# Row attention, spectral recurrence, triangle product and convolution over a pixel grid

A Trainium2 kernel in Tile, and a series of changes to it. Each change is traced through the code, then its result is given.

The layers `attention`, `recurrence`, `triangle` and `convolution` pass 128-channel images of 65,536 pixels through DRAM tiles such as `x1T`, `x2T` and `x3T`. In `recurrence` the image is cut into 64 blocks of 1,024 columns. The `order` tuple lists short steps, each with a lag that says how many passes behind the newest block it works, so several blocks are in flight at once. TensorE writes PSUM tiles under the tags `z`, `y` and `s`, while ScalarE and VectorE fill the `wide` and `thin` SBUF tiles. Tile derives the semaphores from reads, writes and slot reuse, and `pin` keeps the steps in the order of the code.

## The inputs

The reference program's inputs, by name, type and shape:

~~~text
x: float32 [1, 256, 256, 128]
L0_conv_ln_scale: float32 [128]
L0_conv_ln_bias: float32 [128]
L0_conv_Wq: float32 [128, 128]
L0_conv_Wk: float32 [128, 128]
L0_conv_Wv: float32 [128, 128]
L0_conv_Wb: float32 [128, 4]
L0_conv_Wg: float32 [128, 128]
L0_conv_Wo: float32 [128, 128]
L1_conv_Wf: float32 [128, 128]
L1_conv_bf: float32 [128]
L1_conv_Wi: float32 [128, 128]
L1_conv_bi: float32 [128]
L1_conv_Wd: float32 [128, 128]
L1_conv_bd: float32 [128]
L1_conv_A_real: float32 [64, 7, 7]
L1_conv_A_imag: float32 [64, 7, 7]
L1_conv_B_real: float32 [64, 7, 7]
L1_conv_B_imag: float32 [64, 7, 7]
L2_conv_ln_in_w: float32 [128]
L2_conv_ln_in_b: float32 [128]
L2_conv_p_in_w: float32 [256, 128]
L2_conv_g_in_w: float32 [256, 128]
L2_conv_ln_out_w: float32 [128]
L2_conv_ln_out_b: float32 [128]
L2_conv_p_out_w: float32 [128, 128]
L2_conv_g_out_w: float32 [128, 128]
L3_conv_kernel: float32 [3, 3, 128, 128]
L3_conv_bias: float32 [128]
L3_conv_W: float32 [128, 128]
~~~

## The kernel

This version passes the check below. Parts that the changes do not touch are left out, as marked.

~~~python
import math
from contextlib import ExitStack
import numpy as np
import concourse.bass as bass
from concourse import mybir
from concourse._compat import with_exitstack
F32 = mybir.dt.float32
AF = mybir.ActivationFunctionType
ALU = mybir.AluOpType
AX = mybir.AxisListType
PSUM = bass.MemoryType.PSUM
DRAM = bass.MemoryType.DRAM
NOSYNC = mybir.DependencyInfo(mybir.DependencyClass.NoSync, mybir.DependencyReason.DATA)
P = 128
N = 256
NPIX = N * N
NCH = NPIX // 512
NH, HD = 4, 32
KS = 7
HC = P // 2
LN_EPS = 1e-5
LN_EXP = "natural_log_exp_and_others"
EXP_TANH = "exp_and_others"
SIGMOID = "sigmoid_and_others"
class Kernel:
    def __init__(self, tc, ins, out):
        self.tc, self.nc, self.out = tc, tc.nc, out
        self.i = ins
        self.last = {}
    def pool(self, **k):
        return self.tc.tile_pool(reuse_waits="tile", **k)
    def chain(self, key, ins):
        prev = self.last.get(key)
        if prev is not None:
            self.tc.add_manual_dep(ins.ins, prev, NOSYNC, reason=key)
        self.last[key] = ins.ins.name
        return ins
    def act(self, out, in_, func, bias=0.0, scale=1.0, **kw):
        return self.nc.scalar.activation(out, in_, func, bias=bias, scale=scale, **kw)
    def table(self, name, key="table"):
        return self.chain(key, self.nc.scalar.preload_act_table_set(name))
    def mm(self, out, lhsT, rhs, start=True, stop=True):
        return self.nc.tensor.matmul(out, lhsT, rhs, start=start, stop=stop)
    def keep_busy(self, psum, n):
        t = psum.tile([P, P], F32, name="busy", tag="busy", bufs=1)
        for _ in range(n):
            self.tc.keep_in_program_order(self.mm(t, self.ident, self.cmat))
    def column(self, pool, src, name):
        t = pool.tile([src.shape[0], 1], F32, name=name)
        self.nc.sync.dma_start(t, src.rearrange("(c o) -> c o", o=1))
        return t
    def load(self, pool, src, name):
        t = pool.tile(list(src.shape), F32, name=name)
        self.nc.sync.dma_start(t, src)
        return t
    def group_affine(self, pool, psum, stats, group, tag, whole=False, shift=None, mv=None, busy=8):
# ... lines 57 to 60 left out
        pm = psum.tile([P, 2], F32, name=f"pm{tag}", tag="gn")
# ... lines 62 to 64 left out
        mg = pool.tile([P, 1], F32, name=f"mg{tag}")
        nc.vector.tensor_copy(mg, pm[:, 0:1])
        d = pool.tile([P, 1], F32, name=f"gd{tag}")
        nc.vector.tensor_sub(d, mv[:, 0:1], mg)
        v = pool.tile([P, 1], F32, name=f"gv{tag}")
        nc.vector.scalar_tensor_tensor(v, d, d, mv[:, 1:2], ALU.mult, ALU.add)
        pv = psum.tile([P, 2], F32, name=f"pv{tag}", tag="gn")
        pin(self.mm(pv[:, 0:1], group, v))
        self.keep_busy(psum, 3)
        sd = pool.tile([P, 1], F32, name=f"sd{tag}")
        self.chain("table", self.act(sd, pv[:, 0:1], AF.Sqrt, bias=self.eps))
        ab = pool.tile([P, 2], F32, name=f"ab{tag}")
# ... lines 77 to 81 left out
    def mean_variance(self, pool, stats, tag, shift):
        nc = self.nc
        mv = pool.tile([P, 2], F32, name=f"mv{tag}")
        if shift is None:
            e, e8 = self.early[tag]
            last, dd = (pool.tile([P, 2], F32, name=f"{n}{tag}") for n in ("ml", "md"))
# ... lines 88 to 92 left out
        else:
            nc.vector.tensor_reduce(mv, stats, AX.X, ALU.add)
            nc.vector.tensor_scalar_mul(mv, mv, 1.0 / NPIX)
            e = pool.tile([P, 2], F32, name=f"me{tag}")
# ... lines 97 to 100 left out
    def early_statistics(self, stats, tag):
        nc, pin = self.nc, self.tc.keep_in_program_order
        e, e8 = self.early[tag]
        pin(nc.vector.bn_aggr(e, stats[:, :NCH * 7 // 8]))
        pin(nc.vector.tensor_scalar_mul(e8, e, 0.875))
    def centering(self, pool, psum, ab, tag):
        lc = pool.tile([P, P], F32, name=f"lc{tag}")
        self.nc.vector.tensor_scalar_mul(lc, self.cmat, ab[:, 0:1])
        pc = psum.tile([P, 2], F32, name=f"pc{tag}", tag="gn")
        self.mm(pc[:, 0:1], self.cmat, ab[:, 1:2])
        cb = pool.tile([P, 1], F32, name=f"cb{tag}")
        self.nc.vector.tensor_copy(cb, pc[:, 0:1])
        return lc, cb
    def layer_norm(self, out, src, lc, cb, work, psum, key):
        nc = self.nc
        n = src.shape[-1]
        zc = psum.tile([P, n], F32, name="zc", tag="zc")
        self.mm(zc, lc, src)
        sq = work.tile([P, n], F32, name="sq", tag="sq")
        self.act(sq, zc, AF.Square, bias=cb)
        var = psum.tile([P, n], F32, name="var", tag="var")
        self.mm(var, self.omat, sq)
        rs = work.tile([P, n], F32, name="rs", tag="rs")
# ... lines 124 to 126 left out
    def constants(self, pool):
# ... lines 128 to 132 left out
        self.eps = pool.tile([P, 1], F32, name="eps")
        nc.vector.memset(self.eps, LN_EPS)
    def kernel_rows(self, sp, ps, HD_):
        nc, I = self.nc, self.i
        CG = HC // 4
        tu = self.load(sp, I["c_rows"], "tu")
        H, ka = [], []
        for n in range(2):
            k = sp.tile([3 * KS, HC, 32], F32, name=f"ka{n}")
# ... lines 142 to 144 left out
        def spectrum(g):
            n, g0 = divmod(2 * g, CG)
            if not g0:
                H.append(sp.tile([P, N, CG], F32, name="H", bufs=2))
            ph = ps.tile([P, 2, N], F32, name="ph", bufs=2)
            for j in range(2):
                for k in range(4):
                    pin(self.mm)(ph[32 * k:32 * k + 32, j], ka[n][:, CG * k + g0 + j, :], tu)
            pin(nc.scalar.copy)(H[n][:, :, g0:g0 + 2].rearrange("q u c -> q c u"), ph)
            if g0 + 2 == CG:
                for k in range(4):
                    nc.gpsimd.dma_start(HD_[n, :, k], H[n][32 * k:32 * k + 2 * KS])
        return spectrum
    def statistics(self, wp, weights, HD_, kept, src):
        nc, I = self.nc, self.i
        V = nc.vector
        x = I["x"].rearrange("b h w c -> (b h w) c")
        NM, KEPT = NPIX // 2048, len(kept)
        mv = wp.tile([P, 2], F32, name="mvx")
        with ExitStack() as c:
# ... lines 165 to 167 left out
            row = sp.tile([1, P], F32, name="row")
            nc.sync.dma_start(row, x[0:1])
            shc = self.column(sp, x[0:1].rearrange("o c -> (o c)"), "shc")
            ones = sp.tile([P, P], F32, name="ones0")
            V.memset(ones, 1.0)
            psh = ps.tile([P, 4, P], F32, name="psh", tag="ph", bufs=2)
            self.mm(psh[:, 0], ones[0:1], row)
            sh = sp.tile([P, P], F32, name="sh")
            V.tensor_copy(sh, psh[:, 0])
            acc = ps.tile([P, 512], F32, name="acc")
# ... lines 178 to 189 left out
            for n, m in enumerate(order):
                if m < KEPT:
                    xin = kept[m]
                else:
                    xin = io.tile([P, 2, 1024], F32, name="xin", bufs=3)
                nc.sync.dma_start(xin, src(m))
                for b in range(2):
                    xs = io.tile([P, 1024], F32, name="xs")
                    pin(V.tensor_tensor)(xs.rearrange("p (t c) -> p t c", t=8), xin[:, b].rearrange("p (t c) -> p t c", t=8),
                                    sh.unsqueeze(1).to_broadcast([P, 8, P]), ALU.subtract)
                    sq = io.tile([P, 1024], F32, name="sqx")
# ... lines 201 to 212 left out
            accs = sp.tile([P, 512], F32, name="accs")
            V.tensor_copy(accs, acc)
            sel = sp.tile([P, 2], F32, name="sel")
# ... lines 216 to 218 left out
            pm = ps.tile([P, 2], F32, name="pmx")
# ... lines 220 to 222 left out
            e = sp.tile([P, 1], F32, name="ex")
# ... lines 224 to 227 left out
    def attention_weights(self, wp):
        nc, tc, I = self.nc, self.tc, self.i
        def load(src, name):
            t = wp.tile(list(src.shape), F32, name=name)
            nc.scalar.dma_start(t, src)
            return t
        lns, lnb = (load(I["L0_conv_ln_" + n].rearrange("(c o) -> c o", o=1), "ln" + n[0]) for n in ("scale", "bias"))
        w, wb, raws = {}, {}, {nm: load(I["L0_conv_W" + nm], "raw" + nm) for nm in "qkvgb"}
        wo = {"f": load(I["L0_conv_Wo"], "wo"), "h": wp.tile([P, P], F32, name="woh")}
        m32 = load(self.i["c_block32"], "m32")
        yield
        with self.pool(name="awp", bufs=1, space=PSUM) as ps0:
            for nm, f in (("q", -1.0 / math.sqrt(HD)), ("k", 1.0), ("v", 1.0), ("g", 1.0), ("b", -1.0)):
                raw = raws[nm]
                m = raw.shape[1]
                pb = ps0.tile([P, 2], F32, name="pb" + nm, tag="gn")
                self.mm(pb[:m, 0:1], raw, lnb)
                wb[nm] = wp.tile([m, 1], F32, name="wb" + nm)
                nc.vector.tensor_scalar_mul(wb[nm], pb[:m, 0:1], 0.5 if nm == "g" else f)
                w[nm] = wp.tile([P, m], F32, name="w" + nm)
# ... lines 248 to 254 left out
        w["32"] = wp.tile([P, 32], F32, name="wb32")
# ... lines 256 to 258 left out
    def later_weights(self, pool):
        nc, I = self.nc, self.i
        W = self.weights = {}
# ... lines 262 to 264 left out
        W["ev"] = pool.tile([P, 2 * N], F32, name="ev")
# ... lines 266 to 271 left out
        W["bv"] = self.column(pool, I["L3_conv_bias"], "bv")
    def row_transforms(self, t, HD_, b):
        for n in range(2):
            for r in range(2):
                o = 64 * n + 32 * r
                for j in range(2):
                    self.nc.sync.dma_start(t[o:o + 2 * KS, j].rearrange("q (k c) -> q k c", k=4),
                                           HD_[n, :, :, b * 4 + r + 2 * j, :])
        return t
    def attention(self, wp, later, xT, x1T, znT, biasD, HD_, stats1, shift1):
        nc, tc, I = self.nc, self.tc, self.i
        V = nc.vector
        x = I["x"].rearrange("b h w c -> (b h w) c")
        NM = NPIX // 2048
        src = lambda m: x[m * 2048:(m + 1) * 2048].rearrange("(b p t) c -> p b (t c)", b=2, t=8)
        with ExitStack() as c:
            bias = wp.tile([P, 2, NH, N], F32, name="bias")
            first = tuple(wp.tile([P, 1024], F32, name=n) for n in ("zn0", "xr0"))
            c1 = c.enter_context(ExitStack())
            kp = c1.enter_context(self.pool(name="kp", bufs=1))
            kept = [kp.tile([P, 2, 1024], F32, name=f"kept{m}") for m in range(7)]
# ... lines 293 to 306 left out
            m32 = work.tile([P, 32], F32, name="mean32", bufs=1)
            V.memset(m32, 1.0 / P)
            spread = work.tile([P, P], F32, name="spread", bufs=1)
# ... lines 310 to 314 left out
            wide = lambda name: ps.tile([P, 1024], F32, name=name, tag="w")
            row = lambda name: ps.tile([P, 512], F32, name=name, tag="r", bufs=2)
            def load(m):
                if m < NM and m not in xin:
                    xin[m] = io.tile([P, 2, 1024], F32, name="xin")
                    nc.sync.dma_start(xin[m], src(m))
            def turn(m):
# ... lines 322 to 324 left out
                xo[m] = io.tile([P, 2, P, 8], F32, name="xo")
# ... lines 326 to 331 left out
            def centre(m, b):
# ... lines 333 to 337 left out
                zs[m, b] = work.tile([P, 1024], F32, name="zs")
                ts(zs[m, b], zc, cb)
                sq[m, b] = work.tile([P, 1024], F32, name="sq")
                act(sq[m, b], zs[m, b], AF.Square)
            def variance(m):
# ... lines 343 to 345 left out
                rs[m] = work.tile([P, 512], F32, name="rs")
                act(rs[m], var, AF.Ln, bias=self.eps)
                act(rs[m], rs[m], AF.Exp, scale=-0.5)
            def normalise(m):
                zn[m] = io.tile([P, 2048], F32, name="zn")
# ... lines 351 to 358 left out
            def pair_bias(m):
# ... lines 360 to 364 left out
                bi = io.tile([P, 512], F32, name="bi")
# ... lines 366 to 375 left out
            for m in range(NM):
# ... lines 377 to 384 left out
                elif m == 12:
                    self.first_rows = self.row_transforms(later.tile([P, 2, HC], F32, name="hs0"), HD_, 0)
# ... lines 387 to 403 left out
    def bounded(self, wp, raws, w, wb, m32):
        nc, tc = self.nc, self.tc
        V = nc.vector
        with ExitStack() as c:
            sp = c.enter_context(self.pool(name="bd", bufs=1))
            ps = c.enter_context(self.pool(name="bdp", bufs=2, space=PSUM))
            wide = sp.tile([P, P], F32, name="wide")
            V.tensor_copy(wide.rearrange("c (h d) -> c h d", h=NH), w["b"].unsqueeze(2).to_broadcast([P, NH, HD]))
            bcol = {}
            sums = sp.tile([P, 8], F32, name="sums")
            junk = sp.tile([P, P], F32, name="junk")
            gram = {}
            for nm, t in (("q", w["q"]), ("k", w["k"]), ("g", w["g"]), ("b", wide)):
                pg = ps.tile([P, P], F32, name="gram" + nm, tag="bd")
                self.mm(pg, t, t)
                gram[nm] = sp.tile([P, P], F32, name="gr" + nm)
# ... lines 420 to 423 left out
            for n, nm in ((1, "q"), (2, "k"), (5, "g"), (6, "b")):
                j2 = sp.tile([P, P], F32, name="j" + nm)
# ... lines 426 to 429 left out
            pb = ps.tile([P, P], F32, name="pbw", tag="bd")
            rawb = sp.tile([P, P], F32, name="rawb")
            V.tensor_copy(rawb.rearrange("c (h d) -> c h d", h=NH), raws["b"].unsqueeze(2).to_broadcast([P, NH, HD]))
            self.mm(pb[:, 0:1], rawb, self.lnb)
            cst = sp.tile([P, 2], F32, name="cst")
            V.tensor_copy(cst[:, 0:1], pb[:, 0:1])
            V.tensor_copy(cst[:, 1:2], wb["g"])
            c2 = sp.tile([P, 2], F32, name="c2")
            V.tensor_tensor(c2, cst, cst, ALU.mult)
            ph = ps.tile([P, P], F32, name="phs", tag="bd")[:, :5]
            self.mm(ph, m32, sums[:, 0:5])
            hs = sp.tile([P, 5], F32, name="hs5")
            V.tensor_copy(hs, ph)
            t = sp.tile([P, 8], F32, name="terms")
# ... lines 444 to 451 left out
            tot = sp.tile([P, 1], F32, name="tot")
            V.tensor_reduce(tot, t, AX.X, ALU.add)
            pt = ps.tile([P, P], F32, name="ptot", tag="bd")[:1]
            nc.tensor.transpose(pt, tot, self.ident)
            top = sp.tile([1, 2], F32, name="top")
            V.tensor_reduce(top[:, 0:1], pt, AX.X, ALU.max)
            V.tensor_scalar(top[:, 1:2], top[:, 0:1], 30.0, 0.0, ALU.is_lt, ALU.add)
            fl = wp.tile([1, 1], mybir.dt.int32, name="flag")
            V.tensor_copy(fl, top[:, 1:2])
            return fl
    def attend_bounded(self, xT, x1T, znT, bias, first, w, wo, stats1, shift1):
        nc, tc = self.nc, self.tc
        V = nc.vector
        with ExitStack() as c:
            cp = c.enter_context(self.pool(name="f0", bufs=1))
            tab = nc.scalar.preload_act_table_set(LN_EXP)
            def act(*a, **k):
                ins = self.act(*a, **k)
                tc.add_manual_dep(ins.ins, tab.ins.name, NOSYNC, reason="table")
                return ins
            ones = cp.tile([P, HD], F32, name="ones")
            V.memset(ones, 1.0)
            bT = cp.tile([P, NH, 2, N], F32, name="bT")
# ... lines 475 to 480 left out
            tt, stt, bn = pin(V.tensor_tensor), pin(V.scalar_tensor_tensor), pin(V.bn_stats)
            loaded, t, e, es, ks, nd, dn, og, x1s = {0: first}, {}, {}, {}, {}, {}, {}, {}, {}
            def chunk(rp):
                m = rp // 2
                if m not in loaded:
                    cols = slice(m * 1024, m * 1024 + 1024)
                    zn = io.tile([P, 1024], F32, name="zn2")
                    nc.sync.dma_start(zn, znT[:, cols])
                    xr = io.tile([P, 1024], F32, name="xr", bufs=3)
                    nc.sync.dma_start(xr, xT[:, cols])
                    loaded[m] = zn, xr
                s = slice((rp % 2) * 512, (rp % 2) * 512 + 512)
                return tuple(x[:, s] for x in loaded[m])
            def project(rp, nm):
                if rp >= N // 2:
                    return
                z = chunk(rp)[0]
                o = pj.tile([P, 4, P] if nm == "v" else [P, 512], F32, name="t" + nm)
                if nm == "v":
                    pv = ps.tile([P, 4, P], F32, name="ppv", tag="pj")
                    for ch in range(4):
                        mm(pv[:, ch, :], z[:, ch * P:(ch + 1) * P], w["v"])
                    act_i(o, pv, AF.Identity)
                else:
                    pp = ps.tile([P, 512], F32, name="pp" + nm, tag="pj")
                    mm(pp, w[nm], z)
                    if nm == "g":
                        act_t(o, pp, AF.Exp, scale=-1.0)
                    else:
                        act_i(o, pp, AF.Identity)
                t[rp, nm] = o
            def score(i):
                if i >= N:
                    return
                q, k, r = t[i // 2, "q"], t[i // 2, "k"], i % 2
                sc = [ps.tile([P, 2, 2, N], F32, name="sc", tag="sc") for _ in range(2)]
                for kc in range(2):
                    for h in range(NH):
                        hs = slice(h * HD, (h + 1) * HD)
                        mm(sc[h // 2][:, h % 2, kc, :], k[hs, r * N + kc * P:r * N + (kc + 1) * P],
                                q[hs, r * N:(r + 1) * N])
                for p2 in range(2):
                    e[i, p2] = sc[p2]
            def biased(i, p2):
                if i < N:
                    if not p2:
                        es[i] = hp.tile([P, NH, 2, N], F32, name="e", bufs=4)
                    hs = slice(2 * p2, 2 * p2 + 2)
                    tt(es[i][:, hs], e[i, p2], bT[:, hs], ALU.add)
            def exponent(i, p2):
                if i < N:
                    x = es[i][:, 2 * p2:2 * p2 + 2]
                    act_t(x, x, AF.Exp, scale=-1.0)
            def fold(i):
                x = ks[i] = hp.tile([P, NH, N], F32, name="ks")
                tt(x, es[i][:, :, 0], es[i][:, :, 1], ALU.add)
            def values(rp):
                v = t[rp, "v"]
                nd[rp] = ps.tile([P, 2, 2, N], F32, name="nd", **({"tag": "sc"} if rp == N // 2 - 1 else {"bufs": 1}))
                for r in range(2):
                    i = 2 * rp + r
                    for kc in range(2):
                        for h in range(NH):
                            hs = slice(h * HD, (h + 1) * HD)
                            mm(nd[rp][hs, r, 0], v[:, 2 * r + kc, hs], es[i][:, h, kc], start=kc == 0, stop=kc == 1)
                    for h in range(NH):
                        mm(nd[rp][h * HD:(h + 1) * HD, r, 1], ones, ks[i][:, h])
            def gated(rp):
                d = dn[rp] = hp.tile([P, 2, N], F32, name="dn")
                stt(d, t[rp, "g"].rearrange("p (r n) -> p r n", r=2), 1.0, nd[rp][:, :, 1], ALU.add, ALU.mult)
            def inverse(rp):
                if rp >= 0:
                    act_t(dn[rp], dn[rp], AF.Ln)
                    act_t(dn[rp], dn[rp], AF.Exp, scale=-1.0)
            def divide(rp):
                if rp >= 0:
                    og[rp] = pj.tile([P, 512], F32, name="og")
                    tt(og[rp].rearrange("p (r n) -> p r n", r=2), nd[rp][:, :, 0], dn[rp], ALU.mult)
            def output(rp):
                if rp < 0:
                    return
                xr = chunk(rp)[1]
                if rp % 2 == 0:
                    x1s[rp // 2] = io.tile([P, 1024], F32, name="x1")
                x1 = x1s[rp // 2]
                s = slice((rp % 2) * 512, (rp % 2) * 512 + 512)
                px = ps.tile([P, 512], F32, name="px", tag="pj")
                mm(px, wo["f"], og[rp])
                stt(x1[:, s], px, 1.0, xr, ALU.mult, ALU.add, accum_out=stats1[:, 0, rp:rp + 1])
                if rp % 2 == 1:
                    nc.gpsimd.dma_start(x1T[:, (rp - 1) * 512:(rp + 1) * 512], x1)
            def squares(rp):
                if rp >= 0:
                    junk = hp.tile([P, 512], F32, name="junk", bufs=1)
                    s = slice((rp % 2) * 512, (rp % 2) * 512 + 512)
                    act_t(junk, x1s[rp // 2][:, s], AF.Square, bias=shift1, accum_out=stats1[:, 1, rp:rp + 1])
# ... lines 577 to 579 left out
            for h in range(0, NH, 2):
                pt = ps.tile([P, 2, 2, 2, P], F32, name="pbt", tag="sc")
# ... lines 582 to 593 left out
            for rp in range(N // 2 - 1):
                a, b = 2 * rp, 2 * rp + 1
                score(a + 2)
                inverse(rp - 1)
                biased(a + 2, 0)
                biased(a + 2, 1)
                divide(rp - 1)
                for nm in "qkvg":
                    if nm == "g":
                        exponent(a + 2, 0)
                    project(rp + 2, nm)
                fold(a)
                fold(b)
                output(rp - 1)
# ... lines 608 to 628 left out
    def attend_any(self, xT, x1T, znT, bias, w, wo, stats1, shift1):
        nc, tc = self.nc, self.tc
        with ExitStack() as c:
# ... lines 632 to 635 left out
            parts = cp.tile([P, N // 2, 6], F32, name="parts")
            mv, m2 = cp.tile([P, 2], F32, name="mvany"), cp.tile([P, 1], F32, name="m2any")
            ps = c.enter_context(self.pool(name="a2s", bufs=2, space=PSUM))
            with tc.For_i(0, N // 2) as rp:
                zn = io.tile([P, 512], F32, name="zn2")
                nc.sync.dma_start(zn, znT[:, bass.ds(rp * 512, 512)])
                xr = io.tile([P, 512], F32, name="xr")
                nc.sync.dma_start(xr, xT[:, bass.ds(rp * 512, 512)])
                x1 = io.tile([P, 512], F32, name="x1")
                self.attend(rp, zn, xr, x1, w, wo["h"], bias, pj, hp, ps, parts)
                nc.sync.dma_start(x1T[:, bass.ds(rp * 512, 512)], x1)
            V = nc.vector
# ... lines 648 to 652 left out
    def attend(self, rp, zn, xr, x1, w, wo, bias, pj, hp, ps, stats1):
# ... lines 654 to 656 left out
        for nm in ("q", "k", "g"):
            pp = ps.tile([P, 512], F32, name="pp" + nm, tag="pj")
            self.mm(pp, w[nm], z)
            t = pj.tile([P, 512], F32, name="t" + nm)
# ... lines 661 to 668 left out
        pv = ps.tile([P, 4, P], F32, name="ppv", tag="pj")
        for ch in range(4):
            self.mm(pv[:, ch, :], z[:, ch * P:(ch + 1) * P], w["v"])
        v = pj.tile([P, 4, P], F32, name="tv")
        nc.scalar.copy(v, pv)
        q, k = proj["q"], proj["k"]
        po = ps.tile([P, 2, N], F32, name="po", tag="po", bufs=1)
        for r in range(2):
            for h in range(NH):
                hs = slice(h * HD, (h + 1) * HD)
                sc = ps.tile([P, 2, N], F32, name="sc", tag="sc", bufs=3)
# ... lines 680 to 682 left out
                st = hp.tile([P, 2, N], F32, name="st")
                nc.vector.tensor_tensor(st, sc, bias[:, :, h, :], ALU.add)
                nm = hp.tile([P, 2], F32, name="nm")
                nc.vector.tensor_reduce(nm, st, AX.X, ALU.min)
                su = hp.tile([P, 2], F32, name="su")
# ... lines 688 to 691 left out
                dg = hp.tile([P, 2, P], F32, name="dg")
                for jc in range(2):
                    nc.vector.tensor_scalar_mul(dg[:, jc, :], self.ident, su[:, jc:jc + 1])
                pe = ps.tile([P, 2, N], F32, name="pe", tag="pe")
# ... lines 696 to 698 left out
                at = hp.tile([P, 2, N], F32, name="at")
# ... lines 700 to 705 left out
        og = pj.tile([P, 512], F32, name="og")
        nc.vector.tensor_tensor(og, po.rearrange("c r j -> c (r j)"), proj["g"], ALU.mult)
        px = ps.tile([P, 512], F32, name="px", tag="pj")
# ... lines 709 to 711 left out
    def recurrence(self, x1T, x2T, HD_, stats1, shift1, stats2, shift2):
        nc, tc, I = self.nc, self.tc, self.i
        V = nc.vector
        MUL, ADD, SUB, MAX = ALU.mult, ALU.add, ALU.subtract, ALU.max
        NB = N // 4
        with ExitStack() as c:
            wp = c.enter_context(self.pool(name="rw", bufs=1))
            W = self.weights
            ev = W["ev"]
            negid = wp.tile([P, P], F32, name="negid")
            V.tensor_scalar_mul(negid, self.ident, -1.0)
            gw, gb = {}, {}
            with self.pool(name="rwp", bufs=2, space=PSUM) as ps0:
                ab, mg, _ = self.group_affine(wp, ps0, stats1, self.g4, "1", True, shift=shift1)
                V.tensor_scalar_mul(shift2, mg, -1.0)
                abc = wp.tile([P, 2, 2], F32, name="abc")
                pab = ps0.tile([P, 2, 2], F32, name="pab", tag="gn")
# ... lines 729 to 732 left out
                for g, add in (("f", 2.0), ("i", 0.0), ("d", 0.0)):
                    raw, b0 = W["W" + g], W["b" + g]
                    pb = ps0.tile([P, 2], F32, name="rpb" + g, tag="gn")
# ... lines 736 to 739 left out
                    gb[g] = wp.tile([P, 2], F32, name="gb" + g)
                    V.scalar_tensor_tensor(gb[g], b0, add, pb, ADD, ADD)
                    gw[g] = wp.tile([P, P], F32, name="gw" + g)
# ... lines 743 to 746 left out
            D = [{} for _ in range(NB)]
# ... lines 748 to 752 left out
            def act(out, in_, func, **kw):
                want = tables.get(func)
                if want not in (None, current[0]):
                    pin(nc.scalar.preload_act_table_set(want))
                    current[0] = want
                return pin(self.act(out, in_, func, **kw))
            def load(b):
                d = D[b]
                xf = d["xf"] = io.tile([P, 1024], F32, name="xf", bufs=4)
                nc.sync.dma_start(xf, x1T[:, b * 1024:(b + 1) * 1024])
                xc = d["xc"] = io.tile([P, 2, 512], F32, name="xc")
                for half in range(2):
                    src = x1T[:, b * 1024 + half * 512:b * 1024 + (half + 1) * 512]
                    nc.sync.dma_start(xc[half * HC:(half + 1) * HC], src.rearrange("(r c) n -> c r n", c=HC))
                d["hs"] = self.first_rows if b == 0 else self.row_transforms(io.tile([P, 2, HC], F32, name="hs"), HD_, b)
            def wide(d, n, bufs=1):
                d[n] = tp.tile([P, 2, 512], F32, name=n, tag="w" + n, bufs=bufs)
                return d[n]
            def thin(d, n, bufs=1):
                d[n] = tp.tile([P, 512], F32, name=n, tag="h" + n, bufs=bufs)
                return d[n]
            def tt(out, a, b_, op):
                pin(V.tensor_tensor(out, a, b_, op))
            def stt(out, a, k, b_, op0, op1):
                pin(V.scalar_tensor_tensor(out, a, k, b_, op0, op1))
            def gate(d, g):
                z = d["z" + g] = ps.tile([P, 2, 512], F32, name="z" + g, tag="z")
                for ri in range(2):
                    for half in range(2):
                        pin(self.mm(z[half * HC:(half + 1) * HC, ri, :], gw[g][:, ri * HC:(ri + 1) * HC],
                                    d["xf"][:, half * 512:(half + 1) * 512]))
            def spectrum(d, n, name):
                z = d[name] = ps.tile([P, 2, 2, N], F32, name=name, tag="z")
                for r in range(2):
                    o = slice(64 * n + 32 * r, 64 * n + 32 * r + 2 * KS)
                    pin(self.mm(z[:, r].rearrange("p i v -> p (i v)"), d["hs"][o].rearrange("q h c -> q (h c)"), ev[o]))
            def total(d, name, pairs):
                n = len(pairs)
                z = d[name] = ps.tile([P, n, 512], F32, name=name, tag="y" if n == 2 else "s", bufs=1 if n == 2 else 2)
                for i, terms in enumerate(pairs):
                    for k, (m, t) in enumerate(terms):
                        pin(self.mm(z[:, i], m, t, start=k == 0, stop=k == len(terms) - 1))
            def real_and_imaginary(d, name, p0, p1):
                total(d, name, [[(self.ident, p0[:, 0]), (negid, p1[:, 1])], [(self.ident, p0[:, 1]), (self.ident, p1[:, 0])]])
            def halves(d, out, name, z, func):
                for ri in range(2):
                    act(out[:, ri], d[z][:, ri], func, bias=gb[name][:, ri:ri + 1])
            def squared(d, out, a):
                act(thin(d, out), d[a], AF.Square)
            def za(d): spectrum(d, 0, "za")
            def a2(d): act(rows(wide(d, "a2")), d["za"], AF.Square)
            def m2(d): total(d, "m2", [[(self.ident, d["a2"][:, 0]), (self.ident, d["a2"][:, 1])]])
            def lm(d): act(thin(d, "mag", 2), d["m2"][:, 0], AF.Ln, bias=1e-8)
            def mg(d): act(d["mag"], d["mag"], AF.Exp, scale=0.5)
            def lb(d): act(thin(d, "inv", 2), d["mag"], AF.Ln, bias=1e-8)
            def iv(d): act(d["inv"], d["inv"], AF.Exp, bias=math.log(0.95), scale=-1.0)
            def zd(d): gate(d, "d")
            def ab(d): halves(d, wide(d, "az"), "d", "zd", AF.Identity)
            def ae(d): act(wide(d, "ex"), d["az"], AF.Sigmoid, scale=-1.0)
            def al_(d): act(d["ex"], d["ex"], AF.Ln, bias=1e-37)
            def q(d): stt(wide(d, "q", 2), d["ex"], -1.0, d["az"], MUL, MAX)
            def sg(d): act(d["mag"], d["mag"], AF.Sigmoid)
            def s(d): tt(thin(d, "s"), d["mag"], d["inv"], MUL)
            def zf(d): gate(d, "f")
            def f(d): halves(d, wide(d, "f", 2), "f", "zf", AF.Sigmoid)
            def zi(d): gate(d, "i")
            def ig(d): halves(d, wide(d, "ig"), "i", "zi", AF.Sigmoid)
            def zaa(d): act(wide(d, "ar"), d["za"].rearrange("p r i v -> p i r v"), AF.Copy)
            def A(d):
                sb = d["s"].rearrange("p (r v) -> p r v", v=N).unsqueeze(2).to_broadcast([P, 2, 2, N])
                tt(rows(wide(d, "A", 2)), rows(d["ar"]), sb, MUL)
            def A2(d): act(wide(d, "A2"), d["A"], AF.Square)
            def pa(d): total(d, "pa", [[(self.ident, d["A2"][:, 0]), (self.ident, d["A2"][:, 1])]])
            def ff(d): tt(thin(d, "ff"), d["f"][:, 0], d["f"][:, 1], MUL)
            def pf(d): tt(thin(d, "fs"), d["f"][:, 0], d["f"][:, 1], ADD)
            def t(d): tt(thin(d, "t", 2), d["fs"], d["A"][:, 0], MUL)
            def d_(d): tt(thin(d, "d", 2), d["pa"][:, 0], d["ff"], MUL)
            def D_(d): stt(thin(d, "D", 2), d["d"], 1.0, d["t"], ADD, SUB)
            def xn(d):
                wide(d, "xn")
                for ri in range(2):
                    act(d["xn"][:, ri], d["xc"][:, ri], AF.Identity, bias=abc[:, ri, 1:2], scale=abc[:, ri, 0:1])
            def zb(d): spectrum(d, 1, "zb")
            def bx_part(d, i): tt(rows(wide(d, f"p{i}")), d["zb"][:, :, i:i + 1, :].to_broadcast([P, 2, 2, N]), rows(d["xn"]), MUL)
            def p0(d): bx_part(d, 0)
            def p1(d): bx_part(d, 1)
            def bx(d): real_and_imaginary(d, "bx", d["p0"], d["p1"])
            def qg(d): tt(d["q"], d["q"], d["ig"], MUL)
            def v(d): stt(wide(d, "v", 2), d["q"], 0.1, d["bx"], MUL, MUL)
            def tq2(d): squared(d, "tq2", "t")
            def dn2(d): squared(d, "dn2", "d")
            def tr2(d): stt(thin(d, "tr2"), d["d"], -2.0, d["tq2"], MUL, ADD)
            def u2(d): tt(thin(d, "u2"), d["t"], d["tr2"], MUL)
            def tq4(d): squared(d, "tq4", "tr2")
            def dn4(d): squared(d, "dn4", "dn2")
            def tr4(d): stt(thin(d, "tr4"), d["dn2"], -2.0, d["tq4"], MUL, ADD)
            def u4(d): tt(thin(d, "u4"), d["u2"], d["tr4"], MUL)
            def tq8(d): squared(d, "tq8", "tr4")
            def dn8(d): squared(d, "dn8", "dn4")
            def tr8(d): stt(thin(d, "tr8"), d["dn4"], -2.0, d["tq8"], MUL, ADD)
            def u8(d): tt(thin(d, "u8", 2), d["u4"], d["tr8"], MUL)
            def tq16(d): squared(d, "tq16", "tr8")
            def tr16(d): stt(thin(d, "tr16"), d["dn8"], -2.0, d["tq16"], MUL, ADD)
            def xa(d): stt(thin(d, "g", 2), d["t"], -2.0, d["u8"], ADD, MUL)
            def xb(d): tt(d["g"], d["g"], d["tr16"], SUB)
            def lD(d): act(d["D"], d["D"], AF.Ln)
            def eD(d): act(d["D"], d["D"], AF.Exp, bias=math.log(0.5), scale=-1.0)
            def be(d): stt(d["g"], d["g"], 2.0, d["D"], ADD, MUL)
            def e_(d): stt(d["t"], d["t"], -1.0, d["g"], ADD, MUL)
            def al(d): tt(d["t"], d["u8"], d["t"], SUB)
            def y0(d): tt(wide(d, "y0"), d["A"], both(d["v"][:, 0]), MUL)
            def y1(d): tt(wide(d, "y1"), d["A"], both(d["v"][:, 1]), MUL)
            def av(d): real_and_imaginary(d, "av", d["y0"], d["y1"])
            def yf(d): tt(wide(d, "yf"), d["av"], d["f"], MUL)
            def t1(d): tt(wide(d, "t1"), both(d["t"]), d["v"], MUL)
            def yb(d): tt(d["yf"], d["yf"], both(d["g"]), MUL)
            def pox(d):
                d["po"] = ps.tile([P, 2, 512], F32, name="po", tag="y", bufs=1)
                for half in range(2):
                    pin(self.mm(d["po"][:, half], self.ident, d["xf"][:, half * 512:(half + 1) * 512], stop=False))
            def ordered(d, t, stop):
                for half in range(2):
                    hs = slice(half * HC, (half + 1) * HC)
                    for ri in range(2):
                        pin(self.mm(d["po"][ri * HC:(ri + 1) * HC, half], self.ident[hs, hs], t[hs, ri], start=False, stop=stop))
            def po1(d): ordered(d, d["t1"], False)
            def po2(d): ordered(d, d["yf"], True)
            def ev_(d):
                d["x2"] = io.tile([P, 1024], F32, name="x2")
                b = d["b"]
                act(d["x2"], d["po"].rearrange("p h n -> p (h n)"), AF.Identity, accum_out=stats2[:, 0, b:b + 1])
                nc.gpsimd.dma_start(x2T[:, b * 1024:(b + 1) * 1024], d["x2"])
            def bn(d):
                b = d["b"]
                junk = io.tile([P, 1024], F32, name="x2q", bufs=1)
                act(junk, d["x2"], AF.Square, bias=shift2, accum_out=stats2[:, 1, b:b + 1])
                d.clear()
            order = (
                (zd, 0), (y0, 2), (tr16, 2), (za, 0), (xn, 1), (ff, 1), (A2, 1), (ab, 0), (pa, 1), (av, 2), (ae, 0),
                (xb, 2), (d_, 1), (eD, 2), (pf, 1), (a2, 0), (al_, 0), (be, 2), (zaa, 0), (dn2, 1), (t, 1), (dn4, 1),
                (m2, 0), (e_, 2), (lm, 0), (yf, 2), (zb, 1), (al, 2), (D_, 1), (t1, 2), (yb, 2), (pox, 2), (tq2, 1),
                (po1, 2), (po2, 2), (mg, 0), (tr2, 1), (lb, 0), (lD, 1), (zf, 0), (p0, 1), (p1, 1), (iv, 0), (u2, 1),
                (sg, 0), (tq4, 1), (ev_, 2), (f, 0), (q, 0), (tr4, 1), (s, 0), (dn8, 1), (zi, 1), (u4, 1), (A, 0),
                (bx, 1), (tq8, 1), (ig, 1), (tr8, 1), (qg, 1), (bn, 2), (u8, 1), (tq16, 1), (v, 1), (xa, 1), (y1, 1),
# ... lines 897 to 906 left out
    def triangle(self, x2T, x3T, znT, prodD, stats2, shift2, stats3, prepare):
        nc, tc, I = self.nc, self.tc, self.i
        V = nc.vector
        NB, G, CQ = NPIX // 1024, 4, P // 4
# ... lines 911 to 915 left out
        MUL, ADD = ALU.mult, ALU.add
        with ExitStack() as c:
            wp = c.enter_context(self.pool(name="tw", bufs=1))
            with self.pool(name="twp", bufs=2, space=PSUM) as ps0:
                ab = self.group_affine(wp, ps0, stats2, self.g4, "2", shift=shift2, busy=11)
                lc, cb = self.centering(wp, ps0, ab, "2")
                W = self.weights
                lnw, lnb, low, lob = (W[n] for n in ("in_w", "in_b", "out_w", "out_b"))
                wpg, oraw, we = W, W["o"], W["e"]
                pb = ps0.tile([P, 2], F32, name="tpbo", tag="gn")
                self.mm(pb[:, 0:1], oraw, lob)
                wbo = wp.tile([P, 1], F32, name="twbo")
                V.tensor_copy(wbo, pb[:, 0:1])
                wo = wp.tile([P, P], F32, name="two")
                V.tensor_scalar_mul(wo, oraw, low)
                wf = wp.tile([P, G, 4, CQ], F32, name="wf")
# ... lines 932 to 937 left out
            m32 = wp.tile([P, 32], F32, name="tmean")
            V.memset(m32, 1.0 / P)
            spread = wp.tile([P, P], F32, name="tspread")
            V.memset(spread, 1.0 / 32)
            def variance(ps, work, sq):
                var = ps.tile([P, 512], F32, name="var", tag="r", bufs=2)
                for k in range(4):
                    mm(var[32 * k:32 * k + 32], m32, sq[k // 2][:, (k % 2) * 512:(k % 2 + 1) * 512])
                rs = work.tile([P, 512], F32, name="rs")
# ... lines 947 to 949 left out
            def spreads(ps, rs):
                pr = [ps.tile([P, 1024], F32, name="pr", tag="w") for _ in range(2)]
                for k in range(4):
                    mm(pr[k // 2][:, (k % 2) * 512:(k % 2 + 1) * 512], spread[32 * k:32 * k + 32], rs[32 * k:32 * k + 32])
                return pr
            with ExitStack() as c1:
# ... lines 956 to 959 left out
                def load(m):
                    if m < NB // 2:
                        xin[m] = io.tile([P, 2048], F32, name="xin")
                        nc.sync.dma_start(xin[m], x2T[:, m * 2048:(m + 1) * 2048])
                def centre(m, b):
                    if m >= NB // 2:
                        return
                    zc = ps.tile([P, 1024], F32, name="zc", tag="w")
# ... lines 968 to 970 left out
                    zs[m, b] = work.tile([P, 1024], F32, name="zs")
                    add(zs[m, b], zc, cb)
                def square(m, b):
                    if m < NB // 2:
                        sq[m, b] = work.tile([P, 1024], F32, name="sq")
                        act(sq[m, b], zs[m, b], AF.Square)
# ... lines 977 to 982 left out
                for m in range(NB // 2):
# ... lines 984 to 990 left out
                    zn = zp.tile([P, 2048], F32, name="zn", tag="zt")
# ... lines 992 to 996 left out
            with ExitStack() as c1:
                LR = c1.enter_context(self.pool(name="tl", bufs=1)).tile([P, 2, 2, 2 * CQ, P], F32, name="LR")
# ... lines 999 to 1002 left out
                for g in range(G):
                    for b in range(NB):
                        if b % 2 == 0:
                            zt = zp.tile([P, 2048], F32, name="zt", tag="zt")
                            nc.sync.dma_start(zt, znT[:, b * 1024:(b + 2) * 1024])
                        z = ps.tile([P, 8, P], F32, name="z", bufs=3)
# ... lines 1009 to 1011 left out
                        sg = work.tile([P, 8, 2 * CQ], F32, name="sg")
# ... lines 1013 to 1016 left out
                    for d in range(CQ):
                        po = ps.tile([P, 2, 2, P], F32, name="po")
# ... lines 1019 to 1021 left out
                        o = io.tile([P, 2, P, 2], F32, name="o")
# ... lines 1023 to 1028 left out
            with ExitStack() as c1:
# ... lines 1030 to 1032 left out
                D = [{} for _ in range(NB // 2)]
                def product(wt, src, h, name):
                    z = ps.tile([P, 2, 512], F32, name=name, tag="w")
                    for k in range(2):
                        mm(z[:, k], wt, src[:, h * 1024 + k * 512:h * 1024 + (k + 1) * 512])
                    return flat(z)
                def load(p):
                    if p < NB // 2:
                        for n, src in (("zn", znT), ("pr", prodD), ("xin", x2T)):
                            t = D[p][n] = io.tile([P, 2048], F32, name=n)
                            for c0, c1 in ((0, 96), (96, P)) if n == "pr" and p == 0 else ((0, P),):
                                nc.sync.dma_start(t[c0:c1], src[c0:c1, p * 2048:(p + 1) * 2048])
                def centre(p):
                    if p < NB // 2:
                        d = D[p]
                        d["zs"], d["sq"] = [], []
                        for h in range(2):
                            zc = product(self.cmat, d["pr"], h, "zc")
                            z = work.tile([P, 1024], F32, name="zs")
                            act(z, zc, AF.Copy)
                            d["zs"].append(z)
                            sq = work.tile([P, 1024], F32, name="sq")
                            act(sq, z, AF.Square)
                            d["sq"].append(sq)
                def stats(h):
                    for k in range(2):
                        o = h * 1024 + k * 512
                        bn(stats3[:, 4 * p + 2 * h + k, :], x3[:, o:o + 512])
                def gates(p):
# ... lines 1062 to 1065 left out
                    for h in range(2):
                        ga = work.tile([P, 1024], F32, name="ga")
# ... lines 1068 to 1074 left out
                for p in range(NB // 2):
                    d = D[p]
                    load(p + 2)
                    on, py, x3 = [], [], io.tile([P, 2048], F32, name="x3")
# ... lines 1079 to 1083 left out
                    for h in range(2):
                        on.append(work.tile([P, 1024], F32, name="on"))
# ... lines 1086 to 1109 left out
    def transformed_taps(self, late, kt, wd, bv):
        nc, tc = self.nc, self.tc
        U = late.tile([P, 6, 3, P], F32, name="U")
        bw = late.tile([P, 1], F32, name="bwc")
        self.late = U, bw
        V = nc.vector
        MUL, ADD, SUB = ALU.mult, ALU.add, ALU.subtract
        with ExitStack() as c:
            ps = c.enter_context(self.pool(name="cwp", bufs=2, space=PSUM))
            wt = c.enter_context(self.pool(name="cwt", bufs=1, side="right"))
            pb = ps.tile([P, 2], F32, name="cpb")
            self.mm(pb[:, 0:1], wd, bv)
            V.tensor_copy(bw, pb[:, 0:1])
            kw = wt.tile([P, 3, 3, P], F32, name="kw")
            for t in range(3):
                pk = ps.tile([P, 3, P], F32, name="cpk")
# ... lines 1126 to 1129 left out
            h = wt.tile([P, 3, P], F32, name="h")
            e = wt.tile([P, 3, P], F32, name="e")
# ... lines 1132 to 1144 left out
    def convolution(self, x3T, stats3, late):
        nc, tc, I = self.nc, self.tc, self.i
        V, G = nc.vector, nc.gpsimd
        MUL, ADD, SUB = ALU.mult, ALU.add, ALU.subtract
        out = self.out.rearrange("b h (t p) c -> (b h) p t c", t=2)
        ROWS, W = 16, N + 2
        U, bwc = self.late
        NB = N // ROWS
        xrs, xps, vs, tmp = {}, {}, {}, {}
        def load(blk):
            if blk >= NB:
                return
            r0 = blk * ROWS
            s0, s1 = max(1 - r0, 0), min(ROWS + 2, N + 1 - r0)
            xr = late.tile([P, ROWS + 2, N], F32, name="xr")
            cuts = list(range(s0, s1, 6)) + [s1]
            xrs[blk] = xr, list(zip(cuts, cuts[1:]))
            for s, t in xrs[blk][1]:
                nc.sync.dma_start(xr[:, s:t, :],
                                  x3T[:, (r0 - 1 + s) * N:(r0 - 1 + t) * N].rearrange("c (r w) -> c r w", w=N))
        load(0)
        with ExitStack() as c:
            wp = c.enter_context(self.pool(name="cx", bufs=1))
            bw = wp.tile([P, P], F32, name="bw")
            with ExitStack() as c0:
                ps0 = c0.enter_context(self.pool(name="cxp", bufs=2, space=PSUM))
                ab, mg, sd = self.group_affine(wp, ps0, stats3, self.g4, "3", True, busy=26)
                dg = wp.tile([P, P], F32, name="dg3")
# ... lines 1173 to 1175 left out
                bc = wp.tile([P, P], F32, name="bc")
                V.tensor_scalar(bc, bwc.to_broadcast([P, P]), mg, 0.0, ADD, ADD)
                pbw = ps0.tile([P, P], F32, name="cpbw")
# ... lines 1179 to 1185 left out
            def normalise(blk):
# ... lines 1187 to 1190 left out
                xp = xps[blk] = io.tile([P, ROWS + 4, W], F32, name="xp")
# ... lines 1192 to 1200 left out
            def transform(blk, part, gs=slice(0, 4)):
# ... lines 1202 to 1206 left out
                T = lambda n: tp.tile([P, 4, W], F32, name=n)[:, gs]
                if blk not in vs:
                    vs[blk] = io.tile([P, 6, 4, W], F32, name="v")
# ... lines 1210 to 1228 left out
            def products(blk, half):
                v, m = vs[blk], {}
                for i in (1, 2, 0, 3, 4, 5) if blk == 0 else (1, 2, 3, 4, 0, 5):
                    m[i] = pm.tile([P, 2, 2, P], F32, name=f"m{i}", tag="m")
# ... lines 1233 to 1238 left out
            def rows(blk, half, m):
                Y = lambda n: yp.tile([P, 2, 2 * P], F32, name=n)
                m1, m4, p_, q_, r_, s_ = (Y(n) for n in ("m1s", "m4s", "p", "q", "r", "s"))
                f = lambda t: t.rearrange("p g (t c) -> p (g t) c", c=P)
                V.tensor_tensor(f(m1), f(m[1]), bw.unsqueeze(1).to_broadcast([P, 4, P]), ADD)
                V.tensor_tensor(p_, m[2], m1, ADD)
                V.tensor_tensor(q_, m1, m[2], SUB)
                ys = yp.tile([P, 2, 4, 2, P], F32, name="ys")
                y = [ys[:, :, k].rearrange("p g t c -> p g (t c)") for k in range(4)]
                nc.scalar.copy(m4, m[4])
                V.tensor_tensor(r_, m[3], m4, ADD)
                V.tensor_tensor(s_, m[3], m4, SUB)
                V.scalar_tensor_tensor(y[1], s_, 2.0, q_, MUL, ADD)
                V.scalar_tensor_tensor(y[2], r_, 4.0, p_, MUL, ADD)
                V.tensor_tensor(y[0], r_, p_, ADD)
                V.scalar_tensor_tensor(y[3], s_, 8.0, q_, MUL, ADD)
                V.tensor_tensor(y[0], m[0], y[0], ADD)
                V.tensor_tensor(y[3], m[5], y[3], ADD)
                row = blk * ROWS + 8 * half
                nc.gpsimd.dma_start(out[row:row + 8].rearrange("r p t c -> p (r t) c"),
                                    ys.rearrange("p g k t c -> p (g k t) c"))
# ... lines 1260 to 1270 left out
    def run(self, ctx):
        nc, tc = self.nc, self.tc
        const = ctx.enter_context(tc.tile_pool(name="const", bufs=1))
        dram = ctx.enter_context(tc.tile_pool(name="dram", bufs=1, space=DRAM))
        image = lambda n: dram.tile([P, NPIX], F32, name=n)
        self.constants(const)
        stats = {"3": const.tile([P, NCH, 6], F32, name="stats3")}
        stats["1"] = const.tile([P, 2, N // 2], F32, name="stats1")
        shift1 = const.tile([P, 1], F32, name="shift1")
        stats["2"] = const.tile([P, 2, N // 4], F32, name="stats2")
        shift2 = const.tile([P, 1], F32, name="shift2")
        xT, x1T, x2T, x3T, znT = (image(n) for n in ("xT", "x1T", "x2T", "x3T", "znT"))
        biasD = dram.tile([NH, NPIX], F32, name="biasD")
        HD_ = dram.tile([2, 2 * KS, 4, N, HC // 4], F32, name="HD")
        prodD = image("prodD")
        self.early = {n: [const.tile([P, 2], F32, name=f"early{k}{n}") for k in range(2)] for n in "3"}
# ... lines 1287 to 1291 left out
        def late():
            if not pools:
                pools.append(ctx.enter_context(self.pool(name="cw", bufs=1, side="right")))
            return pools[0]
# ... lines 1296 to 1298 left out
def tile_kernel(ctx: ExitStack, tc, ins, out):
    Kernel(tc, ins, out).run(ctx)
# ... lines 1301 to 1313 left out
_RENAMED = {"L2_conv_p_in_w": "L2_p_in", "L2_conv_g_in_w": "L2_g_in", "L2_conv_p_out_w": "L2_p_out",
            "L2_conv_g_out_w": "L2_g_out", "L3_conv_kernel": "L3_kernel"}
def arrays_of(inputs):
# ... lines 1317 to 1332 left out
    for g in "fid":
        arrays["L1_b" + g] = np.ascontiguousarray(np.tile(arrays.pop("L1_conv_b" + g).reshape(2, HC).T, (2, 1)))
    return arrays
def kernel(**inputs):
# ... lines 1337 to 1341 left out
    aps = {n: nc.dram_tensor(f"in_{n}_dram", a.shape, mybir.dt.from_np(a.dtype), kind="ExternalInput").ap()
           for n, a in arrays.items()}
    out = nc.dram_tensor("out_0_dram", (1, N, N, P), F32, kind="ExternalOutput").ap()
# ... lines 1345 to 1349 left out
~~~

## The check

Each version is built for the chip and then run in the instruction-level simulator with its race detector on. The run must end, and the outputs must be finite and agree with the reference within bounds. A version can fail by a data race (a PSUM bank conflict among them), a semaphore race, a deadlock, NaN or inf, wrong values, a read of memory that it has not written, or a refusal by the build. The simulator fills memory that was never written with NaN and refuses most reads of bytes that still belong to an earlier tile. Tile gives a tile its slot at its first write; tiles of one tag take their slots in the order in which the code first writes them, while other ready work may be reordered; a deadlock over slots is found when the kernel is built.

## Change 1, to the kernel above

This one passes the check and is taken as given; a later change starts from it.

~~~diff
--- before.py
+++ after.py
@@ -773,6 +773,8 @@
                 return d[n]
             def tt(out, a, b_, op):
                 pin(V.tensor_tensor(out, a, b_, op))
+            def gt(out, a, b_, op):
+                pin(nc.gpsimd.tensor_tensor(out, a, b_, op))
             def stt(out, a, k, b_, op0, op1):
                 pin(V.scalar_tensor_tensor(out, a, k, b_, op0, op1))
             def gate(d, g):
@@ -797,8 +799,8 @@
             def halves(d, out, name, z, func):
                 for ri in range(2):
                     act(out[:, ri], d[z][:, ri], func, bias=gb[name][:, ri:ri + 1])
-            def squared(d, out, a):
-                act(thin(d, out), d[a], AF.Square)
+            def squared(d, out, a, bufs=1):
+                act(thin(d, out, bufs), d[a], AF.Square)
             def za(d): spectrum(d, 0, "za")
             def a2(d): act(rows(wide(d, "a2")), d["za"], AF.Square)
             def m2(d): total(d, "m2", [[(self.ident, d["a2"][:, 0]), (self.ident, d["a2"][:, 1])]])
~~~

## Change 2, to the kernel above

~~~diff
--- before.py
+++ after.py
@@ -802,9 +802,9 @@
             def za(d): spectrum(d, 0, "za")
             def a2(d): act(rows(wide(d, "a2")), d["za"], AF.Square)
             def m2(d): total(d, "m2", [[(self.ident, d["a2"][:, 0]), (self.ident, d["a2"][:, 1])]])
-            def lm(d): act(thin(d, "mag", 2), d["m2"][:, 0], AF.Ln, bias=1e-8)
+            def lm(d): act(thin(d, "mag"), d["m2"][:, 0], AF.Ln, bias=1e-8)
             def mg(d): act(d["mag"], d["mag"], AF.Exp, scale=0.5)
-            def lb(d): act(thin(d, "inv", 2), d["mag"], AF.Ln, bias=1e-8)
+            def lb(d): act(thin(d, "inv"), d["mag"], AF.Ln, bias=1e-8)
             def iv(d): act(d["inv"], d["inv"], AF.Exp, bias=math.log(0.95), scale=-1.0)
             def zd(d): gate(d, "d")
             def ab(d): halves(d, wide(d, "az"), "d", "zd", AF.Identity)
~~~

The change cuts the `mag` and `inv` tiles of `recurrence` from two slots each to one. Two things are to be checked: whether `s`, the last reader of `mag` and `inv`, stands in `order` before the next block's `lm` and `lb` write those slots, and whether the waits this adds between ScalarE and VectorE form no cycle with the pinned program order.

`order` lists `(lm, 0)`, `(mg, 0)`, `(lb, 0)`, `(iv, 0)`, `(sg, 0)` and `(s, 0)` in that sequence. All six carry lag 0, so a block goes through them within one pass. `lm` writes `mag`, `mg` and `sg` rewrite it in place, and `lb` and `s` read it. `lb` writes `inv`, `iv` rewrites it, and `s` reads it. No other step names either tile; `A` takes `d["s"]`, which has a tag of its own. The next block's `lm` and `lb` belong to the next pass, behind `s`, so one slot of each tag is enough.

With one slot, `lm` and `lb` of block b+1 on ScalarE wait for `s` of block b on VectorE. That `s` needs `sg` and `iv` of block b, which stand ahead of it in the same pass. `act` and `tt` pin their instructions in code order, and each added wait points back along that order, so no circle can close. The cut also returns 2 × 2,048 bytes per partition, and no pool grows.

Verdict: it passes the check.

Result: the version passed the check.

## Change 3, on top of change 1

This one passes the check and is taken as given; later changes start from it.

~~~diff
--- before.py
+++ after.py
@@ -764,7 +764,7 @@
                 for half in range(2):
                     src = x1T[:, b * 1024 + half * 512:b * 1024 + (half + 1) * 512]
                     nc.sync.dma_start(xc[half * HC:(half + 1) * HC], src.rearrange("(r c) n -> c r n", c=HC))
-                d["hs"] = self.first_rows if b == 0 else self.row_transforms(io.tile([P, 2, HC], F32, name="hs"), HD_, b)
+                d["hs"] = self.first_rows if b == 0 else self.row_transforms(io.tile([P, 2, HC], F32, name="hs", bufs=4), HD_, b)
             def wide(d, n, bufs=1):
                 d[n] = tp.tile([P, 2, 512], F32, name=n, tag="w" + n, bufs=bufs)
                 return d[n]
@@ -816,19 +816,15 @@
             def sg(d): act(d["mag"], d["mag"], AF.Sigmoid)
             def s(d): tt(thin(d, "s"), d["mag"], d["inv"], MUL)
             def zf(d): gate(d, "f")
-            def f(d): halves(d, wide(d, "f", 2), "f", "zf", AF.Sigmoid)
+            def f(d): halves(d, wide(d, "f", 3), "f", "zf", AF.Sigmoid)
             def zi(d): gate(d, "i")
             def ig(d): halves(d, wide(d, "ig"), "i", "zi", AF.Sigmoid)
-            def zaa(d): act(wide(d, "ar"), d["za"].rearrange("p r i v -> p i r v"), AF.Copy)
-            def A(d):
-                sb = d["s"].rearrange("p (r v) -> p r v", v=N).unsqueeze(2).to_broadcast([P, 2, 2, N])
-                tt(rows(wide(d, "A", 2)), rows(d["ar"]), sb, MUL)
-            def A2(d): act(wide(d, "A2"), d["A"], AF.Square)
-            def pa(d): total(d, "pa", [[(self.ident, d["A2"][:, 0]), (self.ident, d["A2"][:, 1])]])
-            def ff(d): tt(thin(d, "ff"), d["f"][:, 0], d["f"][:, 1], MUL)
+            def zaa(d): act(wide(d, "ar", 3), d["za"].rearrange("p r i v -> p i r v"), AF.Copy)
+            def fs_(d): tt(d["f"], d["f"], both(d["s"]), MUL)
+            def ff(d): tt(thin(d, "ff", 2), d["f"][:, 0], d["f"][:, 1], MUL)
             def pf(d): tt(thin(d, "fs"), d["f"][:, 0], d["f"][:, 1], ADD)
-            def t(d): tt(thin(d, "t", 2), d["fs"], d["A"][:, 0], MUL)
-            def d_(d): tt(thin(d, "d", 2), d["pa"][:, 0], d["ff"], MUL)
+            def t(d): gt(thin(d, "t", 2), d["fs"], d["ar"][:, 0], MUL)
+            def d_(d): tt(thin(d, "d"), d["m2"][:, 0], d["ff"], MUL)
             def D_(d): stt(thin(d, "D", 2), d["d"], 1.0, d["t"], ADD, SUB)
             def xn(d):
                 wide(d, "xn")
@@ -840,15 +836,15 @@
             def p1(d): bx_part(d, 1)
             def bx(d): real_and_imaginary(d, "bx", d["p0"], d["p1"])
             def qg(d): tt(d["q"], d["q"], d["ig"], MUL)
-            def v(d): stt(wide(d, "v", 2), d["q"], 0.1, d["bx"], MUL, MUL)
-            def tq2(d): squared(d, "tq2", "t")
+            def v(d): stt(wide(d, "v"), d["q"], 0.1, d["bx"], MUL, MUL)
+            def tq2(d): squared(d, "tq2", "t", 3)
             def dn2(d): squared(d, "dn2", "d")
             def tr2(d): stt(thin(d, "tr2"), d["d"], -2.0, d["tq2"], MUL, ADD)
             def u2(d): tt(thin(d, "u2"), d["t"], d["tr2"], MUL)
             def tq4(d): squared(d, "tq4", "tr2")
             def dn4(d): squared(d, "dn4", "dn2")
             def tr4(d): stt(thin(d, "tr4"), d["dn2"], -2.0, d["tq4"], MUL, ADD)
-            def u4(d): tt(thin(d, "u4"), d["u2"], d["tr4"], MUL)
+            def u4(d): gt(thin(d, "u4"), d["u2"], d["tr4"], MUL)
             def tq8(d): squared(d, "tq8", "tr4")
             def dn8(d): squared(d, "dn8", "dn4")
             def tr8(d): stt(thin(d, "tr8"), d["dn4"], -2.0, d["tq8"], MUL, ADD)
@@ -861,9 +857,9 @@
             def eD(d): act(d["D"], d["D"], AF.Exp, bias=math.log(0.5), scale=-1.0)
             def be(d): stt(d["g"], d["g"], 2.0, d["D"], ADD, MUL)
             def e_(d): stt(d["t"], d["t"], -1.0, d["g"], ADD, MUL)
-            def al(d): tt(d["t"], d["u8"], d["t"], SUB)
-            def y0(d): tt(wide(d, "y0"), d["A"], both(d["v"][:, 0]), MUL)
-            def y1(d): tt(wide(d, "y1"), d["A"], both(d["v"][:, 1]), MUL)
+            def al(d): gt(d["t"], d["u8"], d["t"], SUB)
+            def y0(d): tt(wide(d, "y0"), d["ar"], both(d["v"][:, 0]), MUL)
+            def y1(d): tt(wide(d, "y1"), d["ar"], both(d["v"][:, 1]), MUL)
             def av(d): real_and_imaginary(d, "av", d["y0"], d["y1"])
             def yf(d): tt(wide(d, "yf"), d["av"], d["f"], MUL)
             def t1(d): tt(wide(d, "t1"), both(d["t"]), d["v"], MUL)
@@ -880,22 +876,23 @@
             def po1(d): ordered(d, d["t1"], False)
             def po2(d): ordered(d, d["yf"], True)
             def ev_(d):
-                d["x2"] = io.tile([P, 1024], F32, name="x2")
+                d["x2"] = io.tile([P, 1024], F32, name="x2", bufs=1)
                 b = d["b"]
                 act(d["x2"], d["po"].rearrange("p h n -> p (h n)"), AF.Identity, accum_out=stats2[:, 0, b:b + 1])
-                nc.gpsimd.dma_start(x2T[:, b * 1024:(b + 1) * 1024], d["x2"])
+            def st(d):
+                b = d["b"]
+                pin(nc.gpsimd.dma_start(x2T[:, b * 1024:(b + 1) * 1024], d["x2"]))
             def bn(d):
                 b = d["b"]
                 junk = io.tile([P, 1024], F32, name="x2q", bufs=1)
                 act(junk, d["x2"], AF.Square, bias=shift2, accum_out=stats2[:, 1, b:b + 1])
-                d.clear()
             order = (
-                (zd, 0), (y0, 2), (tr16, 2), (za, 0), (xn, 1), (ff, 1), (A2, 1), (ab, 0), (pa, 1), (av, 2), (ae, 0),
-                (xb, 2), (d_, 1), (eD, 2), (pf, 1), (a2, 0), (al_, 0), (be, 2), (zaa, 0), (dn2, 1), (t, 1), (dn4, 1),
-                (m2, 0), (e_, 2), (lm, 0), (yf, 2), (zb, 1), (al, 2), (D_, 1), (t1, 2), (yb, 2), (pox, 2), (tq2, 1),
-                (po1, 2), (po2, 2), (mg, 0), (tr2, 1), (lb, 0), (lD, 1), (zf, 0), (p0, 1), (p1, 1), (iv, 0), (u2, 1),
-                (sg, 0), (tq4, 1), (ev_, 2), (f, 0), (q, 0), (tr4, 1), (s, 0), (dn8, 1), (zi, 1), (u4, 1), (A, 0),
-                (bx, 1), (tq8, 1), (ig, 1), (tr8, 1), (qg, 1), (bn, 2), (u8, 1), (tq16, 1), (v, 1), (xa, 1), (y1, 1),
+                (dn4, 2), (za, 0), (pf, 1), (av, 3), (a2, 0), (ff, 1), (yf, 3), (lD, 2), (tq8, 2), (yb, 3), (al, 3),
+                (zb, 2), (t1, 3), (m2, 0), (al_, 1), (zaa, 0), (lm, 0), (mg, 0), (pox, 3), (po1, 3), (lb, 0), (d_, 1),
+                (p1, 2), (dn8, 2), (iv, 0), (p0, 2), (t, 1), (eD, 2), (po2, 3), (tr8, 2), (u4, 2), (D_, 1), (zd, 0),
+                (q, 1), (u8, 2), (ev_, 3), (qg, 1), (tq2, 1), (bx, 2), (tq16, 2), (sg, 0), (xn, 1), (zf, 0),
+                (tr16, 2), (xa, 2), (s, 0), (xb, 2), (st, 3), (v, 2), (tr2, 1), (y1, 2), (ab, 0), (ae, 0), (zi, 0),
+                (y0, 2), (dn2, 1), (f, 0), (be, 2), (bn, 3), (u2, 1), (fs_, 0), (tq4, 1), (ig, 0), (e_, 2), (tr4, 1),
             )
             deep = max(lag for _, lag in order)
             load(0)
~~~

## Change 4, on top of change 3

~~~diff
--- before.py
+++ after.py
@@ -758,7 +758,7 @@
                 return pin(self.act(out, in_, func, **kw))
             def load(b):
                 d = D[b]
-                xf = d["xf"] = io.tile([P, 1024], F32, name="xf", bufs=4)
+                xf = d["xf"] = io.tile([P, 1024], F32, name="xf", bufs=5)
                 nc.sync.dma_start(xf, x1T[:, b * 1024:(b + 1) * 1024])
                 xc = d["xc"] = io.tile([P, 2, 512], F32, name="xc")
                 for half in range(2):
@@ -804,9 +804,9 @@
             def za(d): spectrum(d, 0, "za")
             def a2(d): act(rows(wide(d, "a2")), d["za"], AF.Square)
             def m2(d): total(d, "m2", [[(self.ident, d["a2"][:, 0]), (self.ident, d["a2"][:, 1])]])
-            def lm(d): act(thin(d, "mag", 2), d["m2"][:, 0], AF.Ln, bias=1e-8)
+            def lm(d): act(thin(d, "mag"), d["m2"][:, 0], AF.Ln, bias=1e-8)
             def mg(d): act(d["mag"], d["mag"], AF.Exp, scale=0.5)
-            def lb(d): act(thin(d, "inv", 2), d["mag"], AF.Ln, bias=1e-8)
+            def lb(d): act(thin(d, "inv"), d["mag"], AF.Ln, bias=1e-8)
             def iv(d): act(d["inv"], d["inv"], AF.Exp, bias=math.log(0.95), scale=-1.0)
             def zd(d): gate(d, "d")
             def ab(d): halves(d, wide(d, "az"), "d", "zd", AF.Identity)
@@ -848,11 +848,11 @@
             def tq8(d): squared(d, "tq8", "tr4")
             def dn8(d): squared(d, "dn8", "dn4")
             def tr8(d): stt(thin(d, "tr8"), d["dn4"], -2.0, d["tq8"], MUL, ADD)
-            def u8(d): tt(thin(d, "u8", 2), d["u4"], d["tr8"], MUL)
+            def u8(d): tt(thin(d, "u8"), d["u4"], d["tr8"], MUL)
             def tq16(d): squared(d, "tq16", "tr8")
-            def tr16(d): stt(thin(d, "tr16"), d["dn8"], -2.0, d["tq16"], MUL, ADD)
-            def xa(d): stt(thin(d, "g", 2), d["t"], -2.0, d["u8"], ADD, MUL)
-            def xb(d): tt(d["g"], d["g"], d["tr16"], SUB)
+            def tr16(d): stt(thin(d, "tr16", 2), d["dn8"], -2.0, d["tq16"], MUL, ADD)
+            def xa(d): stt(thin(d, "g"), d["t"], -2.0, d["u8"], ADD, MUL)
+            def xb(d): gt(d["g"], d["g"], d["tr16"], SUB)
             def lD(d): act(d["D"], d["D"], AF.Ln)
             def eD(d): act(d["D"], d["D"], AF.Exp, bias=math.log(0.5), scale=-1.0)
             def be(d): stt(d["g"], d["g"], 2.0, d["D"], ADD, MUL)
~~~

The change gives `xf` five slots and `tr16` two, cuts `mag`, `inv`, `u8` and `g` to one, and moves `xb` to GpSimd. Two things are to be checked: whether `yb` and `al` of the older block read `g` and `u8` before `xa` and `u8` of the next block overwrite them, and whether `xb` on GpSimd touches only SBUF and is ordered between `xa` and `be`.

`(u8, 2)` writes the single `u8` slot; `xa` reads it in the same pass and `(al, 3)` reads it last, one pass later. In that pass `(al, 3)` stands ahead of `(u8, 2)`. `(xa, 2)` writes `g`, `xb` and `be` rewrite it, `e_` reads it, and `(yb, 3)` reads it last, ahead of the next `(xa, 2)`. `mag` and `inv` live from `lm` and `lb` to `s`, all at lag 0. Each single slot is released before its next writer, so the waits point back along `order`.

`xb` now calls `gt` on `d["g"]` and `d["tr16"]`, both `thin` tiles of `tp`. Matmuls take `a2` from that same pool as an operand, and the Trainium skill's PSUM page states that TensorE cannot read PSUM, so the pool is SBUF. `order` places `(xa, 2)`, `(xb, 2)`, `(be, 2)` in sequence, and Tile adds the waits across engines for the shared `g`.

Space falls: `xf` adds 4,096 bytes and `tr16` 2,048, while four cuts return 8,192 per partition.

Verdict: it passes the check.

Result: the version passed the check.

## Change 5, on top of change 3

~~~diff
--- before.py
+++ after.py
@@ -758,7 +758,7 @@
                 return pin(self.act(out, in_, func, **kw))
             def load(b):
                 d = D[b]
-                xf = d["xf"] = io.tile([P, 1024], F32, name="xf", bufs=4)
+                xf = d["xf"] = io.tile([P, 1024], F32, name="xf", bufs=5)
                 nc.sync.dma_start(xf, x1T[:, b * 1024:(b + 1) * 1024])
                 xc = d["xc"] = io.tile([P, 2, 512], F32, name="xc")
                 for half in range(2):
@@ -804,9 +804,9 @@
             def za(d): spectrum(d, 0, "za")
             def a2(d): act(rows(wide(d, "a2")), d["za"], AF.Square)
             def m2(d): total(d, "m2", [[(self.ident, d["a2"][:, 0]), (self.ident, d["a2"][:, 1])]])
-            def lm(d): act(thin(d, "mag", 2), d["m2"][:, 0], AF.Ln, bias=1e-8)
+            def lm(d): act(thin(d, "mag"), d["m2"][:, 0], AF.Ln, bias=1e-8)
             def mg(d): act(d["mag"], d["mag"], AF.Exp, scale=0.5)
-            def lb(d): act(thin(d, "inv", 2), d["mag"], AF.Ln, bias=1e-8)
+            def lb(d): act(thin(d, "inv"), d["mag"], AF.Ln, bias=1e-8)
             def iv(d): act(d["inv"], d["inv"], AF.Exp, bias=math.log(0.95), scale=-1.0)
             def zd(d): gate(d, "d")
             def ab(d): halves(d, wide(d, "az"), "d", "zd", AF.Identity)
@@ -844,7 +844,7 @@
             def tq4(d): squared(d, "tq4", "tr2")
             def dn4(d): squared(d, "dn4", "dn2")
             def tr4(d): stt(thin(d, "tr4"), d["dn2"], -2.0, d["tq4"], MUL, ADD)
-            def u4(d): gt(thin(d, "u4"), d["u2"], d["tr4"], MUL)
+            def u4(d): tt(thin(d, "u4"), d["u2"], d["tr4"], MUL)
             def tq8(d): squared(d, "tq8", "tr4")
             def dn8(d): squared(d, "dn8", "dn4")
             def tr8(d): stt(thin(d, "tr8"), d["dn4"], -2.0, d["tq8"], MUL, ADD)
~~~

The change gives `xf` five slots, cuts `mag` and `inv` to one slot each, and moves `u4` from GpSimd to VectorE. Two things are to be checked: whether `s` has read `mag` and `inv` of a block before the next block's `lm` and `lb` take those single slots, and whether the pools still fit in SBUF with the fifth `xf` slot.

`order` has `(lm, 0)`, `(mg, 0)`, `(lb, 0)`, `(iv, 0)`, `(sg, 0)` and `(s, 0)` in that sequence, all at lag 0. `mag` is written by `lm`, rewritten by `mg` and `sg`, and read by `lb` and `s`. `inv` is written by `lb`, rewritten by `iv` and read by `s`. `fs_` reads `f` and the separate `s` tile, neither of these two. The next block's `lm` and `lb` come in the next pass, so `s` has released both slots by then, and their waits point back along the pinned order.

An `xf` slot is 1,024 fp32 values, or 4,096 bytes per partition. A `thin` slot is 512 values, or 2,048 bytes, and one slot each of `mag` and `inv` goes. The `io` pool gains 4,096 bytes while `tp` loses 4,096, so the total equals that of the version it starts from and still fits.

`u4` on VectorE keeps its place: `u2` and `tr4` at lag 1 come a pass earlier, and `(u8, 2)` follows `(u4, 2)`. Its operands and product are unchanged.

Verdict: it passes the check.

Result: the version passed the check.
